# A change to a kernel

A Trainium2 kernel in Tile for eight cores. Each change is traced through the code before it is run; then its result is given, and at the end why.

## The inputs

From the reference program:

~~~python
kernel_name = 'mk_adj_ffn_d2_adj_256_ce8814'
~~~

The reference program's inputs, by name, type and shape, before any split over the cores:

~~~text
x: bfloat16 [2708, 256]
adj: bfloat16 [2708, 2708]
L0_gnn_weight: bfloat16 [256, 256]
L0_gnn_weight_u: bfloat16 [4, 64, 1]
L0_gnn_weight_v: bfloat16 [4, 64, 1]
L0_gnn_bias: bfloat16 [1, 256]
L0_gnn_proj_w: bfloat16 [256, 256]
L0_gnn_proj_b: bfloat16 [256]
L0_ffn_gate_w: bfloat16 [256, 16]
L0_ffn_gate_b: bfloat16 [16]
L0_ffn_w1: bfloat16 [16, 256, 512]
L0_ffn_b1: bfloat16 [16, 512]
L0_ffn_w2: bfloat16 [16, 512, 256]
L0_ffn_b2: bfloat16 [16, 256]
L0_ffn_gamma: bfloat16 [256]
L0_ffn_beta: bfloat16 [256]
L1_gnn_Wqkv: bfloat16 [256, 768]
L1_gnn_bqkv: bfloat16 [768]
L1_gnn_Wout: bfloat16 [256, 256]
L1_gnn_bout: bfloat16 [256]
L1_gnn_graph_bias: bfloat16 [1, 1, 1]
L1_ffn_ln_w: bfloat16 [256]
L1_ffn_ln_b: bfloat16 [256]
L1_ffn_W: bfloat16 [256, 256]
L1_ffn_b: bfloat16 [256]
~~~

## The kernel

This version passes the check below. Parts that the changes do not touch are left out, as marked.

~~~python
import contextlib
import math
import concourse.bass as bass
from concourse import mybir
from concourse.masks import make_identity
BF = mybir.dt.bfloat16
F16 = mybir.dt.float16
F32 = mybir.dt.float32
I32 = mybir.dt.int32
ALU = mybir.AluOpType
ACT = mybir.ActivationFunctionType
AX = mybir.AxisListType
GROUPS = [list(range(8))]
N = 2708
D = 256
BASE = 338
CH = 114
NK = 3
T = CH * NK
TP = 344
NT = 8 * NK
NN = 22
NF = 2688
H = 4
E = 16
EPS = 1e-5
ITERS = 30
LIMIT = 0
def input_shard_spec():
    return {}
def kernel(tc, ins, outs):
    nc = tc.nc
    out = outs[0]
    V, A, G, PE, SP = nc.vector, nc.scalar, nc.gpsimd, nc.tensor, nc.sync
    with contextlib.ExitStack() as es_, contextlib.ExitStack() as moe_stack, contextlib.ExitStack() as a_stack:
        cp = es_.enter_context(tc.sbuf_pool(name="const", bufs=1))
        wp = es_.enter_context(tc.sbuf_pool(name="work", bufs=2))
        mp = moe_stack.enter_context(tc.sbuf_pool(name="moe", bufs=1))
        apool = a_stack.enter_context(tc.sbuf_pool(name="front", bufs=1))
        def cst(shape, dtype, name):
            return cp.tile(shape, dtype, name=name)
        def front(shape, dtype, name):
            return apool.tile(shape, dtype, name=name)
        pid = SP.partition_id()
        x, adj = ins["x"], ins["adj"]
        W = front([128, 2, D], BF, "W")
        A.dma_start(out=W[:], in_=ins["L0_gnn_weight"][:].rearrange("(k p) d -> p k d", p=128))
# ... lines 48 to 52 left out
        A.dma_start(out=x_own[:], in_=x[bass.ds(A.partition_id() * BASE, T), :].rearrange("(k p) c -> p k c", p=CH))
        xT = front([128, 2, 2720], BF, "xT")
        xTe = front([128, 2, 16], BF, "xTe")
        SP.dma_start_transpose(out=xT[:, :, 0:1024], in_=x[0:1024, :])
        adjN = front([128, NN, 352], BF, "adjN")
        adjNe = front([128, NN - 1, 16], BF, "adjNe")
        SP.dma_start_transpose(out=adjN[:, 0:8, 0:336], in_=adj[bass.ds(pid * BASE, 336), 0:1024])
        SP.dma_start_transpose(out=adjNe[:], in_=adj[bass.ds(pid * BASE + T - 16, 16), 0:NF])
        SP.dma_start_transpose(out=xT[:, :, 1024:2704], in_=x[1024:2704, :])
        SP.dma_start_transpose(out=xTe[:], in_=x[2692:2708, :])
        SP.dma_start_transpose(out=adjN[:, 8:NN - 1, 0:336], in_=adj[bass.ds(pid * BASE, 336), 1024:NF])
        pT = front([128, 2, D], BF, "pT")
        SP.dma_start_transpose(out=pT[:], in_=ins["L0_gnn_proj_w"][:])
        fT = front([128, 2, D], BF, "fT")
        SP.dma_start_transpose(out=fT[:], in_=ins["L1_ffn_W"][:])
# ... lines 68 to 70 left out
        w1 = mp.tile([128, E, 2, 512], BF, name="w1")
# ... lines 72 to 74 left out
        SP.dma_start(out=wqkv[:], in_=ins["L1_gnn_Wqkv"][:].rearrange("(k p) d -> p k d", p=128))
        wout = cst([128, 2, D], BF, "wout")
        SP.dma_start(out=wout[:], in_=ins["L1_gnn_Wout"][:].rearrange("(k p) d -> p k d", p=128))
# ... lines 78 to 104 left out
        neghalf = cst([128, 1], F32, "neghalf")
# ... lines 106 to 116 left out
        G.dma_start(out=vecs[0:64, :], in_=ins["L0_ffn_b1"][:].rearrange("e (k p) -> (e k) p", p=128))
        G.dma_start(out=vecs[64:70, :], in_=ins["L1_gnn_bqkv"][:].rearrange("(k p) -> k p", p=128))
        G.dma_start(out=vecs[70:72, :], in_=ins["L1_ffn_ln_w"][:].rearrange("(k p) -> k p", p=128))
        G.dma_start(out=vecs[72:74, :], in_=ins["L1_ffn_ln_b"][:].rearrange("(k p) -> k p", p=128))
# ... lines 121 to 124 left out
        rows = cst([1, 4, D], BF, "rows")
        G.dma_start(out=rows[:, 0, :], in_=ins["L1_gnn_bout"][:].unsqueeze(0))
        G.dma_start(out=rows[:, 1, :], in_=ins["L1_ffn_b"][:].unsqueeze(0))
        G.dma_start(out=rows[:, 2, :], in_=ins["L1_gnn_bqkv"][512:768].unsqueeze(0))
        G.dma_start(out=rows[:, 3, 0:E], in_=ins["L0_ffn_gate_b"][:].unsqueeze(0))
        gb_in = cst([128, 1], BF, "gb_in")
        G.dma_start(out=gb_in[:], in_=ins["L1_gnn_graph_bias"][0, :, :].to_broadcast([128, 1]))
        gw = cst([128, 2, E], BF, "gw")
        G.dma_start(out=gw[:], in_=ins["L0_ffn_gate_w"][:].rearrange("(k p) e -> p k e", p=128))
        b2 = cst([E, D], BF, "b2")
        G.dma_start(out=b2[:], in_=ins["L0_ffn_b2"][:])
# ... lines 136 to 142 left out
        hot = mp.tile([E, E, 128], F16, name="hot")
# ... lines 144 to 147 left out
        with tc.psum_pool(name="ps0", bufs=1) as pp:
            def misc(shape, dtype=F32):
                return pp.tile(shape, dtype, name="misc", tag="misc", bufs=1)
            def center(src, dst_of):
                n = src.shape[2]
                for kc in range(2):
                    m = pp.tile([128, 512], F32, name="cen", tag="at", bufs=2)
                    for k2 in range(2):
                        lhs = cenf if src.dtype == F32 else cenm
                        PE.matmul(m[:, 0:n], lhsT=lhs[:, int(k2 != kc), :], rhs=src[:, k2, :],
                                  start=k2 == 0, stop=k2 == 1)
                    A.copy(dst_of(kc), m[:, 0:n])
            for n in range(18):
                wm = pp.tile([128, 512], F32, name="wm", tag="sp", bufs=2)
# ... lines 162 to 174 left out
            def squares(eng, a, b):
                eng.tensor_tensor(x2T[:, :, a:b], xT[:, :, a:b], xT[:, :, a:b], op=ALU.mult)
            def log_var(s, p, n, tag):
                m2 = wp.tile([p, n], F32, name="m2" + tag, tag="m2" + tag, bufs=1)
                V.tensor_tensor(m2[:], s[:, :, 8], s[:, :, 8], op=ALU.mult)
                vv = wp.tile([p, n], F32, name="vv" + tag, tag="vv" + tag, bufs=1)
                V.scalar_tensor_tensor(vv[:], s[:, :, 9], 1.0 / D, m2[:], op0=ALU.mult, op1=ALU.subtract)
                V.tensor_scalar(vv[:], vv[:], 0.0, None, op0=ALU.max)
                lv = wp.tile([p, n], F32, name="lv" + tag, tag="lv" + tag, bufs=1)
                A.activation(lv[:], vv[:], ACT.Ln, bias=epst[0:p])
                return lv
            def stats(a, b):
                sp_ = pp.tile([128, b - a, 16], F32, name="stp", tag="misc", bufs=1)
                for t in range(a, b):
                    p = min(128, N - t * 128)
                    for kc in range(2):
                        PE.matmul(sp_[0:p, t - a, 0:9], lhsT=xT[:, kc, t * 128:t * 128 + p], rhs=Wf[:, kc, 256:265],
                                  start=kc == 0, stop=kc == 1)
                    for kc in range(2):
                        PE.matmul(sp_[0:p, t - a, 9:10], lhsT=x2T[:, kc, t * 128:t * 128 + p], rhs=ones[:, 0:1],
                                  start=kc == 0, stop=kc == 1)
                return sp_
            def keep_stats(a, b, sp_):
                if b == NN:
                    V.tensor_copy(st[:, a:b - 1, :], sp_[:, 0:b - 1 - a, 0:10])
                    V.tensor_copy(st[0:20, b - 1, :], sp_[0:20, b - 1 - a, 0:10])
                else:
                    V.tensor_copy(st[:, a:b, :], sp_[:, :, 0:10])
            def support(t):
                p = min(128, N - t * 128)
                sp_ = pp.tile([128, D], F32, name="sp", tag="sp", bufs=2)
                for kc in range(2):
                    PE.matmul(sp_[0:p, :], lhsT=xT[:, kc, t * 128:t * 128 + p], rhs=Wf[:, kc, 0:D],
                              start=kc == 0, stop=kc == 1)
                A.copy(s_sb[0:p, t, :, 0:64], sp_[0:p, :].rearrange("p (h o) -> p h o", o=64))
            def factors(a, b, tag, lv):
                n = b - a
                rs = wp.tile([128, n], F32, name="rs" + tag, tag="rs" + tag, bufs=1)
                A.activation(rs[:], lv[:], ACT.Exp, scale=-0.5)
                rb = rs[:].unsqueeze(2).to_broadcast([128, n, 4])
                V.tensor_tensor(F1[:, a:b], st[:, a:b, 0:4], rb, op=ALU.mult)
                A.activation(q1[:, a:b], F1[:, a:b], ACT.Exp, scale=0.8)
                A.activation(s_sb[:, a:b, :, 64], F1[:, a:b], ACT.Exp, scale=0.2)
                V.tensor_tensor(C1[:, a:b], s_sb[:, a:b, :, 64], rb, op=ALU.mult)
            def scale_support(a, b):
                for t in range(a, b):
                    p = min(128, N - t * 128)
                    G.tensor_tensor(s_sb[0:p, t, :, 0:64], s_sb[0:p, t, :, 0:64],
                                    C1[0:p, t, :].unsqueeze(2).to_broadcast([p, H, 64]), op=ALU.mult)
            e_of = {}
            def spread(t):
                p = min(128, N - t * 128)
                e_ = wp.tile([128, H, TP], BF, name="e0", tag="big", bufs=3)
                for h in reversed(range(H)):
                    V.tensor_scalar(e_[0:p, h, :], r_bc[0:p, h, :], q1[0:p, t, h:h + 1], None, op0=ALU.max)
                e_of[t] = e_
            def attend(t, ahead=True):
                p = min(128, N - t * 128)
                if t not in e_of:
# ... lines 234 to 248 left out
            SPLIT = 8
# ... lines 250 to 252 left out
            for kc in range(2):
                tp = pp.tile([128, NK, CH], BF, name="tpx", tag="at", bufs=2)
# ... lines 255 to 258 left out
            fo = pp.tile([CH, NK, 16], F32, name="fo", tag="at", bufs=2)
# ... lines 260 to 274 left out
            if True:
                for k in range(NK):
                    dg = wp.tile([CH, H, CH], BF, name="dg", tag="dg", bufs=3)
                    V.tensor_tensor(dg[:], ident[0:CH, 0:CH].unsqueeze(1).to_broadcast([CH, H, CH]),
                                    rr[:, k, :].unsqueeze(2).to_broadcast([CH, H, CH]), op=ALU.mult)
                    rp = pp.tile([128, H, CH], F32, name="rp", tag="at", bufs=2)
# ... lines 281 to 291 left out
            for k in range(NK):
                a = pp.tile([128, H, 65], F32, name="acc%d" % k, tag="acc%d" % k)
# ... lines 294 to 311 left out
            def adj_t(t):
                c0 = BASE * (t // NK) + CH * (t % NK)
                at = pp.tile([CH, NK, CH], BF, name="at", tag="at", bufs=2)
                for k in range(NK):
                    PE.transpose(at[:, k, :], adj_sb[:, k, c0:c0 + CH], ident[0:CH, 0:CH])
                A.copy(adjT[:, t, :], at[:].rearrange("p k q -> p (k q)"))
# ... lines 318 to 334 left out
            at = pp.tile([20, NK, CH], BF, name="atl", tag="at", bufs=2)
# ... lines 336 to 359 left out
            rec = wp.tile([CH, NK, H], F32, name="rec", tag="rec", bufs=1)
# ... lines 361 to 367 left out
        def taker(pool, tags=None, **kw):
            def take(shape, dtype, name):
                if tags is None:
                    return pool.tile(shape, dtype, name=name, tag=name, **kw)
                tag, bufs = tags[name if name in tags else None]
                return pool.tile(shape, dtype, name=name, tag=tag, bufs=bufs)
            return take
        def row_stats(src, tag):
            p = src.shape[0]
            s6 = wp.tile([p, 6], F32, name="s6" + tag, tag="s6", bufs=4)
            mv = wp.tile([p, 2], F32, name="mv" + tag, tag="mv", bufs=4)
            V.bn_stats(out=s6[:], in_=src)
            V.bn_aggr(out=mv[:], in_=s6[:])
            lv = wp.tile([p, 1], F32, name="lv" + tag, tag="lvc", bufs=4)
            A.activation(lv[:], mv[:, 1:2], ACT.Ln, bias=epst[0:p])
            rs = wp.tile([p, 1], F32, name="rs" + tag, tag="rsc", bufs=4)
            A.activation(rs[:], lv[:], ACT.Exp, scale=-0.5)
            return mv[:, 0:1], rs[:]
        def layernorm_chunk(src, dst, tag):
            mean, rs = row_stats(src, tag)
            V.tensor_scalar(dst, src, mean, rs, op0=ALU.subtract, op1=ALU.mult)
        def chunk_T(pool, src, dst, k, copy):
            tp = pool([128, 2, CH], F16, "rt")
            for kc in range(2):
                PE.transpose(tp[:, kc, :], src[:, kc * 128:(kc + 1) * 128], id16[0:CH, 0:CH])
            copy(dst[:, :, k * CH:(k + 1) * CH], tp[:])
# ... lines 394 to 396 left out
        w2 = mp2.tile([128, E, 4, D], BF, name="w2")
        for e in range(0, E, 2):
            SP.dma_start(out=w2[:, e:e + 2], in_=ins["L0_ffn_w2"][e:e + 2].rearrange("e (k p) d -> p e k d", p=128))
        xn1 = mp2.tile([CH, NK, D], F16, name="xn1")
        x2 = mid.tile([CH, NK, D], F32, name="x2")
        x2h = mid.tile([CH, 2, NK, D], BF, name="x2h")
        xb2 = mid.tile([CH, NK, D], F16, name="xb2")
        xT2 = mid.tile([128, 2, T], F16, name="xT2")
        k_own = mid.tile([128, 2 * T], F16, name="k_own")
        xnT = mp2.tile([128, 2, T], F16, name="xnT")
        gT = mp2.tile([E, T], F16, name="gT")
        xb = mp2.tile([CH, NK, D], F32, name="xb")
        KW, VW = 2 * T, NK * H * 65
        qT = mid.tile([128, H, T], F16, name="qT")
        v_own = mid.tile([128, VW], F16, name="v_own")
        x4 = mid.tile([128, NK, D], BF, name="x4")
        H2 = [[mid.tile([128, 2, 128], F16, name="h2_%d_%d" % (k, b)) for b in range(2)] for k in range(NK)]
        def moe_prepare(alloc):
            gn = wp.tile([CH, NK, E], F16, name="gn", tag="gn", bufs=1)
            gtp = alloc([E, NK, CH], F16, "gtp")
            for k in range(NK):
# ... lines 418 to 423 left out
                ls = wp.tile([CH, E], F32, name="ls", tag="ls", bufs=3)
                V.tensor_copy(ls[:], lg[:])
                m8 = wp.tile([CH, 8], F32, name="m8", tag="m8", bufs=3)
                V.max(out=m8[:], in_=ls[:])
                nm = wp.tile([CH, 1], F32, name="nm", tag="nm", bufs=3)
                V.tensor_scalar(nm[:], m8[:, 0:1], -1.0, None, op0=ALU.mult)
                ge = wp.tile([CH, E], F32, name="ge", tag="ge", bufs=3)
                A.activation(ge[:], ls[:], ACT.Exp, bias=nm[:])
                gm = wp.tile([CH, E], F32, name="gm", tag="gm", bufs=3)
                gs = wp.tile([CH, 1], F32, name="gs", tag="gs", bufs=3)
# ... lines 434 to 440 left out
        def experts(pp, accm, beside):
            hms = {}
            for n in range(E + 1):
                if n < E:
                    hs = wp.tile([128, 4, T], BF, name="hs", tag="big", bufs=3)
                    hms[n] = wp.tile([128, 4, T], BF, name="hm", tag="bigm", bufs=3)
                    for f in range(4):
                        hp = pp.tile([128, T], F32, name="hp", tag="hp", bufs=4)
# ... lines 449 to 452 left out
                    gp = pp.tile([128, T], F32, name="gp", tag="gp", bufs=1)
                    PE.matmul(gp[:], lhsT=hot[:, n, :], rhs=gT[:], start=True, stop=True)
                    g_bc = wp.tile([128, T], BF, name="g_bc", tag="g_bc", bufs=3)
# ... lines 456 to 466 left out
        def residual(accm):
            for k in range(NK):
                PE.matmul(accm[k][:], lhsT=gT[:, k * CH:(k + 1) * CH], rhs=b2[:], start=True, stop=False,
                          skip_group_check=True)
                PE.matmul(accm[k][:], lhsT=id16[0:CH, 0:CH], rhs=xn1[:, k, :], start=False, stop=False,
                          skip_group_check=True)
        def experts_loop(take, accm):
            residual(accm)
            g_bc = wp.tile([128, T], BF, name="g_bcl", tag="g_bc", bufs=3)
            hs = wp.tile([128, 4, T], BF, name="hsl", tag="big", bufs=3)
            hm = wp.tile([128, 4, T], BF, name="hml", tag="bigm", bufs=3)
# ... lines 478 to 497 left out
        def count_ok(src, limit, n, name):
            p, m = src.shape
            sq = wp.tile([p, m], F32, name="sq" + name, tag="sq", bufs=1)
            V.tensor_tensor(sq[:], src, src, op=ALU.mult)
            V.tensor_scalar(sq[:], sq[:], limit * limit, None, op0=ALU.is_le)
            c = wp.tile([p, 1], F32, name="c" + name, tag="okc", bufs=2)
            V.tensor_reduce(c[:], sq[:], op=ALU.add, axis=AX.X)
            V.tensor_scalar(violations[0:p, n:n + 1], c[:], m - 0.5, None, op0=ALU.is_lt)
# ... lines 506 to 508 left out
        flags = cst([1, 2], I32, "flags")
        V.memset(violations[:], 0.0)
        V.memset(onesf[:], 1.0)
        def check(e, pp):
            if e < 8:
                vb = wp.tile([CH, 3 * T], BF, name="vb", tag="vb", bufs=1)
# ... lines 515 to 527 left out
            elif e == 13:
                raise_flag(0, bad[:, 1:2], pp.tile([128, T], F32, name="gp", tag="gp", bufs=1)[0:1, 0:1])
        def raise_flag(n, src, psum):
            PE.matmul(psum, lhsT=src, rhs=onesf[0:src.shape[0], :], start=True, stop=True)
            V.tensor_scalar(flags[:, n:n + 1], psum, 0.5, None, op0=ALU.is_gt)
        def general_layer0(take):
            with tc.sbuf_pool(name="gen0", bufs=1) as gp_:
                Wg = gp_.tile([128, 2, D], BF, name="Wg")
                SP.dma_start(out=Wg[:], in_=ins["L0_gnn_weight"][:].rearrange("(k p) d -> p k d", p=128))
                ag = gp_.tile([CH, N], BF, name="ag")
                f1d = nc.dram_tensor("f1d", [H, NN * 128], F32)
                for h in range(H):
                    SP.dma_start(out=f1d[h, :].rearrange("(t p) -> p t", p=128), in_=F1[:, :, h])
                sg = gp_.tile([128, NN, H, 65], BF, name="sg")
                V.memset(sg[:], 1.0)
                w = gp_.tile([CH, N], F32, name="wg")
                eg = gp_.tile([CH, N], BF, name="eg")
                eT = gp_.tile([128, NN, CH], BF, name="eT")
                mx = gp_.tile([CH, 1], F32, name="mxg")
                rg = gp_.tile([CH, 1], F32, name="rg")
                def supports(t, row, p):
                    xt = gp_.tile([128, D], BF, name="xt", tag="xt", bufs=2)
                    SP.dma_start(out=xt[0:p, :], in_=row)
                    mean, rs = row_stats(xt[0:p, :], "g")
                    xn = gp_.tile([128, D], F16, name="xng", tag="xng", bufs=2)
                    V.tensor_scalar(xn[0:p, :], xt[0:p, :], mean, rs, op0=ALU.subtract, op1=ALU.mult)
                    xr = gp_.tile([128, 2, 128], F16, name="xr", tag="xr", bufs=2)
# ... lines 555 to 600 left out
        accm = [pa.tile([CH, D], F32, name="accm%d" % k, tag="accm%d" % k) for k in range(NK)]
        with tc.psum_pool(name="ps3", bufs=1) as pp:
# ... lines 603 to 612 left out
            ET = mybir.EngineType
# ... lines 614 to 620 left out
        pp = stages.enter_context(tc.psum_pool(name="ps4", bufs=2))
        ordered = contextlib.ExitStack()
        ordered.enter_context(tc.manual_schedule(engines={ET.PE, ET.Activation, ET.DVE}))
        sb, sc_, kps = {}, {}, {}
        def spread_of(k, src, tag):
            s6 = wp.tile([CH, 6], F32, name="s6" + tag, tag="s6", bufs=4)
            mv = wp.tile([CH, 2], F32, name="mv" + tag, tag="mv_" + tag, bufs=3)
            V.bn_stats(out=s6[:], in_=src)
            V.bn_aggr(out=mv[:], in_=s6[:])
            return mv
        def rstd_of(mv, tag):
            lv = wp.tile([CH, 1], F32, name="lv" + tag, tag="lvc", bufs=4)
            A.activation(lv[:], mv[:, 1:2], ACT.Ln, bias=epst[0:CH])
            rs = wp.tile([CH, 1], F32, name="rs" + tag, tag="rs_" + tag, bufs=3)
            A.activation(rs[:], lv[:], ACT.Exp, scale=-0.5)
            return rs
        def after_experts(k):
            mv = spread_of(k, accm[k][:], "b")
            sb[k] = (mv, rstd_of(mv, "b"))
        def second_residual(k):
            mv, rs = sb[k]
            yn = wp.tile([CH, D], F32, name="yn", tag="big", bufs=3)
            V.scalar_tensor_tensor(yn[:], accm[k][:], mv[:, 0:1], bcd[:, 2, :], op0=ALU.subtract, op1=ALU.mult)
            V.scalar_tensor_tensor(x2[:, k, :], yn[:], rs[:], xb[:, k, :], op0=ALU.mult, op1=ALU.add)
            mv = spread_of(k, x2[:, k, :], "c")
            sc_[k] = (mv, rstd_of(mv, "c"))
        def normalize(k):
            mv, rs = sc_[k]
            nm = wp.tile([CH, 1], F32, name="nmc", tag="nmc", bufs=3)
            V.scalar_tensor_tensor(nm[:], mv[:, 0:1], -1.0, rs[:], op0=ALU.mult, op1=ALU.mult)
            A.activation(xb2[:, k, :], x2[:, k, :], ACT.Identity, scale=rs[:], bias=nm[:])
        def keys(k):
            chunk_T(taker(pp, bufs=1), xb2[:, k, :], xT2, k, A.copy)
            kps[k] = pp.tile([128, 2, CH], F32, name="kp", tag="kp")
            for m in range(2):
                for kc in range(2):
                    PE.matmul(kps[k][:, m, :], lhsT=wqkv[:, kc, (2 + m) * 128:(3 + m) * 128],
                              rhs=xT2[:, kc, k * CH:(k + 1) * CH], start=kc == 0, stop=kc == 1)
        def keep_keys(k):
            V.tensor_tensor(k_own[:].rearrange("p (m i) -> p m i", m=2)[:, :, k * CH:(k + 1) * CH], kps[k][:],
                            vt[:, 66:68].unsqueeze(2).to_broadcast([128, 2, CH]), op=ALU.add)
# ... lines 662 to 678 left out
        moe_stack.close()
        lp = es_.enter_context(tc.sbuf_pool(name="late", bufs=1))
        def cst(shape, dtype, name):
            return lp.tile(shape, dtype, name=name)
# ... lines 683 to 688 left out
        with tc.collective(replica_groups=GROUPS, shared_outs=[kall[:], vall[:]], sems=2) as cc:
            k_recv, v_recv = cc.sems
            cc.remote_dma_broadcast_einops(kall[:, :, 0:KW], k_own[:], remote_sem=k_recv, repeat="R p f -> S p R f")
            for k in range(NK):
                vp = pp.tile([CH, H, 64], F32, name="vp", tag="vp", bufs=2)
                vf = vp[:].rearrange("p h o -> p (h o)")
                for kc in range(2):
                    PE.matmul(vf, lhsT=xT2[:, kc, k * CH:(k + 1) * CH], rhs=wqkv[:, kc, 512:768],
                              start=kc == 0, stop=False)
                PE.matmul(vf, lhsT=ones[0:1, 0:CH], rhs=rows[:, 2, :], start=False, stop=True)
                o0 = k * H * 65
                V.tensor_copy(v_own[0:CH, o0:o0 + H * 65].rearrange("p (h o) -> p h o", o=65)[:, :, 0:64], vp[:])
            cc.remote_dma_broadcast_einops(vall[:], v_own[:], remote_sem=v_recv, repeat="R p f -> S p R f")
            for m in range(2):
                qp = pp.tile([128, T], F32, name="qp", tag="kp")
# ... lines 704 to 706 left out
                for n in range(2):
                    p0 = n * 64
                    A.activation(qT[p0:p0 + 64, 2 * m + n, :], qp[p0:p0 + 64, :], ACT.Identity,
                                 bias=vt[p0:p0 + 64, 64 + m:65 + m])
            ordered.close()
            cc.wait_inc(k_recv, 16, acquire=[kall[:]])
            cc.wait_inc(v_recv, 16, acquire=[vall[:]])
        stages.close()
        x3 = cst([CH, NK, D], F32, "x3")
        with tc.psum_pool(name="ps5", bufs=2) as pp:
            banks = []
            for k in range(2):
                a = pp.tile([128, 6, 65], F32, name="bank%d" % k, tag="bank%d" % k, bufs=1)
                PE.matmul(a[:].rearrange("p a b -> p (a b)"), lhsT=zeros[0:CH, 0:128], rhs=zeros[0:CH, 0:390],
                          start=True, stop=False, skip_group_check=True)
                banks.append(a)
            def acc1(k, h):
                return banks[(k * H + h) // 6][:, (k * H + h) % 6, :]
            units = [(t, h) for t in range(NT) for h in range(H)]
            groups = [units[n:n + 3] for n in range(0, len(units), 3)]
            ready = {}
            def scores(gi):
                grp = groups[gi]
                sp_ = pp.tile([128, 3, 512], F32, name="s1", tag="s1")
                for n, (t, h) in enumerate(grp):
                    r, k = divmod(t, NK)
                    c0 = (h // 2) * T + k * CH
                    PE.matmul(sp_[:, n, 0:T], lhsT=kall[:, r, c0:c0 + 128], rhs=qT[:, h, :], start=True, stop=True)
                es = wp.tile([CH, 3, T], BF, name="es", tag="big", bufs=3)
                A.activation(es[:], sp_[0:CH, :, 0:T], ACT.Exp, scale=0.125)
                em = em1[gi % 3]
                ev = em[:, 0:3 * T].rearrange("p (n i) -> p n i", i=T)
                n = 0
                while n < 3:
                    m = n
                    while m < 3 and grp[m][0] == grp[n][0]:
                        m += 1
                    V.tensor_tensor(ev[:, n:m, :], es[:, n:m, :],
                                    adjT[:, grp[n][0], :].unsqueeze(1).to_broadcast([CH, m - n, T]), op=ALU.mult)
                    n = m
                ready[gi] = em
            def values(gi):
                em = ready.pop(gi)
                for n, (t, h) in enumerate(groups[gi]):
                    r, kt = divmod(t, NK)
                    o0 = kt * H * 65 + h * 65
                    for k in range(NK):
                        c0 = n * T + k * CH
                        PE.matmul(acc1(k, h), lhsT=em[:, c0:c0 + 128], rhs=vall[0:CH, r, o0:o0 + 65],
                                  start=False, stop=t == NT - 1, skip_group_check=True)
            ET = mybir.EngineType
            with tc.manual_schedule(engines={ET.PE, ET.Activation, ET.DVE}):
# ... lines 759 to 764 left out
            o1 = cst([CH, NK, D], F16, "o1")
            rec = wp.tile([CH, NK * H], F32, name="rec1", tag="rec1", bufs=1)
            for b in range(2):
                V.reciprocal(rec[:, b * 6:b * 6 + 6], banks[b][0:CH, :, 64])
            o1f = o1[:].rearrange("p k (h o) -> p (k h) o", o=64)
            for b in range(2):
                V.tensor_tensor(o1f[:, b * 6:b * 6 + 6, :], banks[b][0:CH, :, 0:64],
                                rec[:, b * 6:b * 6 + 6].unsqueeze(2).to_broadcast([CH, 6, 64]), op=ALU.mult)
            tc.keep_in_program_order(A.preload_act_table_set("silu_and_others"))
        xn3 = cst([CH, NK, D], F16, "xn3")
        s6d = cst([CH, NK, 6], F32, "s6d")
        mvd = cst([CH, NK, 2], F32, "mvd")
        oT = cst([128, 2, T], F16, "oT")
        rsd = cst([CH, NK], F32, "rsd")
        vd = cst([CH, NK], F32, "vd")
        def project_out(pp):
            for k in range(NK):
                chunk_T(taker(pp, bufs=2), o1[:, k, :], oT, k, A.copy)
                op_ = pp.tile([CH, D], F32, name="op", tag="op", bufs=3)
                PE.matmul(op_[:], lhsT=ones[0:1, 0:CH], rhs=rows[:, 0, :], start=True, stop=False)
                for n in range(2):
                    PE.matmul(op_[:], lhsT=ident[0:CH, 0:CH], rhs=x2h[:, n, k, :], start=False, stop=False)
                for kc in range(2):
                    PE.matmul(op_[:], lhsT=oT[:, kc, k * CH:(k + 1) * CH], rhs=wout[:, kc, :],
                              start=False, stop=kc == 1)
                V.bn_stats(out=s6d[:, k, :], in_=op_[:])
                A.copy(x3[:, k, :], op_[:])
                V.bn_aggr(out=mvd[:, k, :], in_=s6d[:, k, :])
                V.tensor_scalar(vd[:, k:k + 1], mvd[:, k, 1:2], EPS, None, op0=ALU.add)
                G.tensor_tensor(rsd[:, k:k + 1], vd[:, k:k + 1], neghalf[0:CH], op=ALU.pow)
                V.tensor_scalar(xn3[:, k, :], x3[:, k, :], mvd[:, k, 0:1], rsd[:, k:k + 1],
                                op0=ALU.subtract, op1=ALU.mult)
        def general_layer1(pp):
            with tc.sbuf_pool(name="gen1", bufs=1) as gp_:
                am = gp_.tile([CH, 8, T], BF, name="am")
                keep = gp_.tile([CH, 8, T], BF, name="keep")
                V.memset(keep[:], 1.0)
                euler = gp_.tile([CH, 8], F32, name="euler")
                V.memset(euler[:], math.e)
                V.memset(keep[:, 1:8, 0:4], 0.0)
                m01 = gp_.tile([CH, 8, T], BF, name="m01b")
                gbm = gp_.tile([CH, 8, T], F32, name="gbm")
                low = gp_.tile([CH, 8, T], F32, name="low")
                sc = gp_.tile([CH, 8, T], F32, name="scg")
                pg = gp_.tile([CH, 8, T], BF, name="pg")
                pT_ = gp_.tile([CH, NT, CH], BF, name="pTg")
                mx = gp_.tile([CH, 1], F32, name="mxh")
                rg = gp_.tile([CH, 1], F32, name="rgh")
                with tc.For_i(0, NK, 1) as k:
                    for r in range(8):
                        SP.dma_start(out=am[:, r, :], in_=adj[bass.ds(pid * BASE + k * CH, CH), r * BASE:r * BASE + T])
                    V.tensor_scalar(m01[:], am[:], 0.0, None, op0=ALU.not_equal)
                    V.tensor_scalar(gbm[:], am[:], gb_bc[0:CH], None, op0=ALU.mult)
                    V.tensor_scalar(low[:], m01[:], -1.0, 1e9, op0=ALU.add, op1=ALU.mult)
                    with tc.For_i(0, H // 2, 1) as h2:
                        for hl in range(2):
                            for r in range(8):
                                ps = pp.tile([CH, T], F32, name="scp", tag="scp", bufs=1)
                                PE.matmul(ps[:], lhsT=qT[:].rearrange("p h i -> p (h i)")
                                          [:, bass.ds(h2 * 2 * T + k * CH + hl * T, CH)],
                                          rhs=kall[:, r, bass.ds(h2 * T, T)], start=True, stop=True)
                                V.scalar_tensor_tensor(sc[:, r, :], ps[:], 0.125, gbm[:, r, :],
                                                       op0=ALU.mult, op1=ALU.add)
                            V.tensor_tensor(sc[:], sc[:], m01[:], op=ALU.mult)
                            V.tensor_tensor(sc[:], sc[:], low[:], op=ALU.add)
                            V.tensor_reduce(mx[:], sc[:].rearrange("p r i -> p (r i)"), op=ALU.max, axis=AX.X)
                            V.tensor_scalar(sc[:], sc[:], mx[:], None, op0=ALU.subtract)
                            G.tensor_tensor(sc[:], euler[:].unsqueeze(2).to_broadcast([CH, 8, T]), sc[:], op=ALU.pow)
                            V.tensor_tensor(pg[:], sc[:], keep[:], op=ALU.mult)
                            for t0 in range(0, NT, 8):
                                tp = pp.tile([CH, 8, CH], BF, name="tph", tag="tph", bufs=1)
                                for t in range(t0, t0 + 8):
                                    r, kt = divmod(t, NK)
                                    PE.transpose(tp[:, t - t0, :], pg[:, r, kt * CH:(kt + 1) * CH], ident[0:CH, 0:CH])
                                V.tensor_copy(pT_[:, t0:t0 + 8, :], tp[:])
                            ac = pp.tile([CH, 65], F32, name="ach", tag="ach", bufs=1)
                            for t in range(NT):
                                r, kt = divmod(t, NK)
                                PE.matmul(ac[:], lhsT=pT_[:, t, :],
                                          rhs=vall[0:CH, r, bass.ds(h2 * 130 + (kt * H + hl) * 65, 65)],
                                          start=t == 0, stop=t == NT - 1)
                            V.reciprocal(rg[:], ac[:, 64:65])
                            V.tensor_scalar(o1[:].rearrange("p k c -> p (k c)")
                                            [:, bass.ds(k * D + h2 * 128 + hl * 64, 64)], ac[:, 0:64], rg[:], None,
                                            op0=ALU.mult)
        with tc.psum_pool(name="ps6", bufs=1) as pp:
            project_out(pp)
            inside = wp.tile([CH, NK * H], F32, name="inside", tag="inside", bufs=1)
            V.tensor_scalar(inside[:], rec[:], 1e25, None, op0=ALU.is_le)
            V.scalar_tensor_tensor(inside[:], rec[:], 1e-30, inside[:], op0=ALU.is_ge, op1=ALU.mult)
            V.tensor_reduce(violations[0:CH, 13:14], inside[:], op=ALU.add, axis=AX.X)
            V.scalar_tensor_tensor(bad[0:CH, 0:1], violations[0:CH, 13:14], NK * H - 0.5, bad[0:CH, 0:1],
                                   op0=ALU.is_lt, op1=ALU.add)
            raise_flag(1, bad[0:CH, 0:1], pp.tile([CH, 65], F32, name="ach", tag="ach")[0:1, 0:1])
            with tc.If(nc.values_load(flags[0:1, 1:2], min_val=0, max_val=1) > LIMIT):
                general_layer1(pp)
                project_out(pp)
        G.tensor_tensor(x3[:], x3[:], bpbc[:].unsqueeze(1).to_broadcast([CH, NK, D]), op=ALU.add)
        every = cst([128, 8, NK, D], BF, "every")
        ones16 = cst([1, 128], F16, "ones16")
        V.memset(ones16[:], 1.0)
        ZB = [cst([CH + 1, D], F16, "zb%d" % k) for k in range(NK)]
        DG = [cst([CH + 1, CH], F16, "dgk%d" % k) for k in range(NK)]
        idC = cst([CH, CH], F16, "idC")
        V.tensor_scalar(idC[:], ident[0:CH, 0:CH], float(D), None, op0=ALU.mult)
        for k in range(NK):
            SP.dma_start(out=ZB[k][CH:CH + 1, :], in_=bprow[:])
            SP.dma_start(out=DG[k][CH:CH + 1, :], in_=ones16[0:1, 0:CH])
        ET = mybir.EngineType
        LAST = ITERS * NK
        with tc.psum_pool(name="ps7", bufs=1) as pp, tc.manual_schedule(engines={ET.PE, ET.Activation, ET.DVE, ET.Pool}):
            grs, ys, rss, zzs = {}, {}, {}, {}
            def h2_of(m):
                return H2[m % NK][(m // NK) % 2]
            def gram(m, kc):
                if kc == 0:
                    grs[m] = pp.tile([128, 128], F32, name="gr", tag="gr")
                h2 = h2_of(m)
                PE.matmul(grs[m][:, 0:CH + 2], lhsT=h2[:, kc, :], rhs=h2[:, kc, 0:CH + 2], start=kc == 0, stop=kc == 1)
            def project(m, kc):
                if kc == 0:
                    zzs[m] = pp.tile([128, D], F32, name="zz", tag="zz")
                PE.matmul(zzs[m][:], lhsT=h2_of(m)[:, kc, :], rhs=Gc[:, kc, :], start=kc == 0, stop=kc == 1)
            for n in range(-2, LAST + 1):
                a, b, c = n, n - 1, n - 2
                run_a, run_b, run_c = 0 <= a < LAST, -NK <= b < LAST - NK, -NK <= c < LAST - NK
                if run_c:
                    th = wp.tile([128, 2, CH], F16, name="th", tag="th", bufs=4)
# ... lines 893 to 901 left out
                if run_a:
                    project(a, 1)
                    gr = grs[a]
                    s2 = wp.tile([CH, 1], F32, name="s2", tag="s2", bufs=6)
                    V.tensor_scalar(s2[:], gr[0:CH, CH:CH + 1], gr[0:CH, CH + 1:CH + 2], EPS * D * D,
                                    op0=ALU.mult, op1=ALU.add)
                if run_b and b >= 0:
                    A.mul(DG[b % NK][0:CH, :], idC[:], rss[b][:])
                if run_a:
                    tt = wp.tile([CH, CH], F32, name="tt", tag="tt", bufs=3)
                    ex = wp.tile([CH, 1], F32, name="ex", tag="ex", bufs=6)
                    V.tensor_tensor_reduce(out=tt[:], in0=gr[0:CH, 0:CH], in1=idC[:], scale=1.0, scalar=s2[:],
                                           op0=ALU.mult, op1=ALU.add, accum_out=ex[:])
                    rss[a] = wp.tile([CH, 1], F32, name="rs7", tag="rs7", bufs=6)
                    G.tensor_tensor(rss[a][:], ex[:], neghalf[0:CH], op=ALU.pow)
                    if a < LAST - NK:
                        V.tensor_copy(ZB[a % NK][0:CH, :], zzs[a][0:CH, :])
                    else:
                        k = a % NK
                        rs2 = wp.tile([CH, 1], F32, name="rs2", tag="rs2", bufs=3)
                        V.tensor_scalar(rs2[:], rss[a][:], float(D), None, op0=ALU.mult)
                        V.scalar_tensor_tensor(x4[0:CH, k, :], zzs[a][0:CH, :], rs2[:], x3[:, k, :],
                                               op0=ALU.mult, op1=ALU.add)
                if run_b:
                    k = b % NK
                    ys[b] = [pp.tile([128, CH], F32, name="y%d" % kc, tag="y%d_%d" % (k, kc)) for kc in range(2)]
                    for kc in range(2):
                        if b >= 0:
                            PE.matmul(ys[b][kc][:], lhsT=ZB[k][:, kc * 128:(kc + 1) * 128], rhs=DG[k][:],
                                      start=True, stop=False, skip_group_check=True)
                        else:
                            PE.matmul(ys[b][kc][:], lhsT=xn3[:, k, kc * 128:(kc + 1) * 128], rhs=id16[0:CH, 0:CH],
                                      start=True, stop=False, skip_group_check=True)
                if run_c:
                    for kc in range(2):
                        A.activation(h2_of(c + NK)[:, kc, 0:CH], ys[c][kc][:], ACT.Silu)
                    gram(c + NK, 0)
        with tc.collective(replica_groups=GROUPS, shared_outs=[every[:]], sems=1) as cc:
            (recv,) = cc.sems
            cc.remote_dma_broadcast_einops(every[:].rearrange("p r k c -> p r (k c)"), x4[:].rearrange("p k c -> p (k c)"),
                                           remote_sem=recv, repeat="R p f -> S p R f")
            cc.wait_inc(recv, 16, acquire=[every[:]])
        o3 = out[0:8 * BASE, :].rearrange("(r q) c -> q r c", q=BASE)
        for k in range(NK):
            n = min(CH, BASE - k * CH)
            SP.dma_start(out=o3[k * CH:k * CH + n, :, :], in_=every[0:n, :, k, :])
        SP.dma_start(out=out[8 * BASE:N, :], in_=every[BASE - 2 * CH:CH, 7, 2, :])
~~~

## The check

Each version is built for the chip and then run in the instruction-level simulator with its race detector on. The run must end, and the outputs must be finite and agree with the reference within bounds. A version can fail by a data race, a semaphore race, a deadlock, NaN or inf, wrong values, a read of memory that it has not written, or a refusal by the build. The simulator fills memory that was never written with NaN and refuses most reads of bytes that still belong to an earlier tile. Tile gives a tile its slot at its first write; tiles of one tag take their slots in the order in which the code first writes them, while other ready work may be reordered; a deadlock over slots is found when the kernel is built.

## Change 1, to the kernel above

~~~diff
--- before.py
+++ after.py
@@ -713,7 +713,9 @@
             cc.wait_inc(v_recv, 16, acquire=[vall[:]])
         stages.close()
         x3 = cst([CH, NK, D], F32, "x3")
-        with tc.psum_pool(name="ps5", bufs=2) as pp:
+        tail = contextlib.ExitStack()
+        pp = tail.enter_context(tc.psum_pool(name="ps5", bufs=1))
+        if True:
             banks = []
             for k in range(2):
                 a = pp.tile([128, 6, 65], F32, name="bank%d" % k, tag="bank%d" % k, bufs=1)
@@ -727,7 +729,7 @@
             ready = {}
             def scores(gi):
                 grp = groups[gi]
-                sp_ = pp.tile([128, 3, 512], F32, name="s1", tag="s1")
+                sp_ = ps.tile([128, 3, 512], F32, name="s1", tag="s1", bufs=2)
                 for n, (t, h) in enumerate(grp):
                     r, k = divmod(t, NK)
                     c0 = (h // 2) * T + k * CH
@@ -755,45 +757,39 @@
                         PE.matmul(acc1(k, h), lhsT=em[:, c0:c0 + 128], rhs=vall[0:CH, r, o0:o0 + 65],
                                   start=False, stop=t == NT - 1, skip_group_check=True)
             ET = mybir.EngineType
-            with tc.manual_schedule(engines={ET.PE, ET.Activation, ET.DVE}):
+            with tc.psum_pool(name="ps5s", bufs=2) as ps, tc.manual_schedule(engines={ET.PE, ET.Activation, ET.DVE}):
                 for gi in range(len(groups)):
                     scores(gi)
                     if gi > 1:
                         values(gi - 2)
                 for gi in range(len(groups) - 2, len(groups)):
                     values(gi)
-            o1 = cst([CH, NK, D], F16, "o1")
-            rec = wp.tile([CH, NK * H], F32, name="rec1", tag="rec1", bufs=1)
-            for b in range(2):
-                V.reciprocal(rec[:, b * 6:b * 6 + 6], banks[b][0:CH, :, 64])
-            o1f = o1[:].rearrange("p k (h o) -> p (k h) o", o=64)
-            for b in range(2):
-                V.tensor_tensor(o1f[:, b * 6:b * 6 + 6, :], banks[b][0:CH, :, 0:64],
-                                rec[:, b * 6:b * 6 + 6].unsqueeze(2).to_broadcast([CH, 6, 64]), op=ALU.mult)
-            tc.keep_in_program_order(A.preload_act_table_set("silu_and_others"))
         xn3 = cst([CH, NK, D], F16, "xn3")
         s6d = cst([CH, NK, 6], F32, "s6d")
         mvd = cst([CH, NK, 2], F32, "mvd")
         oT = cst([128, 2, T], F16, "oT")
         rsd = cst([CH, NK], F32, "rsd")
         vd = cst([CH, NK], F32, "vd")
-        def project_out(pp):
-            for k in range(NK):
-                chunk_T(taker(pp, bufs=2), o1[:, k, :], oT, k, A.copy)
-                op_ = pp.tile([CH, D], F32, name="op", tag="op", bufs=3)
-                PE.matmul(op_[:], lhsT=ones[0:1, 0:CH], rhs=rows[:, 0, :], start=True, stop=False)
-                for n in range(2):
-                    PE.matmul(op_[:], lhsT=ident[0:CH, 0:CH], rhs=x2h[:, n, k, :], start=False, stop=False)
-                for kc in range(2):
-                    PE.matmul(op_[:], lhsT=oT[:, kc, k * CH:(k + 1) * CH], rhs=wout[:, kc, :],
-                              start=False, stop=kc == 1)
-                V.bn_stats(out=s6d[:, k, :], in_=op_[:])
-                A.copy(x3[:, k, :], op_[:])
-                V.bn_aggr(out=mvd[:, k, :], in_=s6d[:, k, :])
-                V.tensor_scalar(vd[:, k:k + 1], mvd[:, k, 1:2], EPS, None, op0=ALU.add)
-                G.tensor_tensor(rsd[:, k:k + 1], vd[:, k:k + 1], neghalf[0:CH], op=ALU.pow)
-                V.tensor_scalar(xn3[:, k, :], x3[:, k, :], mvd[:, k, 0:1], rsd[:, k:k + 1],
-                                op0=ALU.subtract, op1=ALU.mult)
+        ops = {}
+        def bias_and_residual(pp, k):
+            ops[k] = pp.tile([CH, D], F32, name="op%d" % k, tag="op%d" % k)
+            PE.matmul(ops[k][:], lhsT=ones[0:1, 0:CH], rhs=rows[:, 0, :], start=True, stop=False)
+            for n in range(2):
+                PE.matmul(ops[k][:], lhsT=ident[0:CH, 0:CH], rhs=x2h[:, n, k, :], start=False, stop=False)
+        def project_out(pp, k):
+            chunk_T(taker(pp, bufs=2), o1[:, k, :], oT, k, A.copy)
+            for kc in range(2):
+                PE.matmul(ops[k][:], lhsT=oT[:, kc, k * CH:(k + 1) * CH], rhs=wout[:, kc, :],
+                          start=False, stop=kc == 1)
+            A.copy(x3[:, k, :], ops[k][:])
+        def moments_out(k):
+            V.bn_stats(out=s6d[:, k, :], in_=ops[k][:])
+            V.bn_aggr(out=mvd[:, k, :], in_=s6d[:, k, :])
+            V.tensor_scalar(vd[:, k:k + 1], mvd[:, k, 1:2], EPS, None, op0=ALU.add)
+            G.tensor_tensor(rsd[:, k:k + 1], vd[:, k:k + 1], neghalf[0:CH], op=ALU.pow)
+        def normalize_out(k):
+            V.tensor_scalar(xn3[:, k, :], x3[:, k, :], mvd[:, k, 0:1], rsd[:, k:k + 1],
+                            op0=ALU.subtract, op1=ALU.mult)
         def general_layer1(pp):
             with tc.sbuf_pool(name="gen1", bufs=1) as gp_:
                 am = gp_.tile([CH, 8, T], BF, name="am")
@@ -819,7 +815,7 @@
                     with tc.For_i(0, H // 2, 1) as h2:
                         for hl in range(2):
                             for r in range(8):
-                                ps = pp.tile([CH, T], F32, name="scp", tag="scp", bufs=1)
+                                ps = pp.tile([CH, T], F32, name="scp", tag="ach", bufs=1)
                                 PE.matmul(ps[:], lhsT=qT[:].rearrange("p h i -> p (h i)")
                                           [:, bass.ds(h2 * 2 * T + k * CH + hl * T, CH)],
                                           rhs=kall[:, r, bass.ds(h2 * T, T)], start=True, stop=True)
@@ -832,7 +828,7 @@
                             G.tensor_tensor(sc[:], euler[:].unsqueeze(2).to_broadcast([CH, 8, T]), sc[:], op=ALU.pow)
                             V.tensor_tensor(pg[:], sc[:], keep[:], op=ALU.mult)
                             for t0 in range(0, NT, 8):
-                                tp = pp.tile([CH, 8, CH], BF, name="tph", tag="tph", bufs=1)
+                                tp = pp.tile([CH, 8, CH], BF, name="tph", tag="ach", bufs=1)
                                 for t in range(t0, t0 + 8):
                                     r, kt = divmod(t, NK)
                                     PE.transpose(tp[:, t - t0, :], pg[:, r, kt * CH:(kt + 1) * CH], ident[0:CH, 0:CH])
@@ -847,20 +843,48 @@
                             V.tensor_scalar(o1[:].rearrange("p k c -> p (k c)")
                                             [:, bass.ds(k * D + h2 * 128 + hl * 64, 64)], ac[:, 0:64], rg[:], None,
                                             op0=ALU.mult)
-        with tc.psum_pool(name="ps6", bufs=1) as pp:
-            project_out(pp)
+        o1 = cst([CH, NK, D], F16, "o1")
+        rec = cst([CH, NK * H], F32, "rec1")
+        o1f = o1[:].rearrange("p k (h o) -> p (k h) o", o=64)
+        pp = tail.enter_context(tc.psum_pool(name="ps6", bufs=1, reuse_waits="tile"))
+        with tc.manual_schedule(engines={ET.PE, ET.Activation, ET.DVE}):
+            for k in range(2):
+                bias_and_residual(pp, k)
+            A.preload_act_table_set("silu_and_others")
+            for b in range(2):
+                bs = slice(b * 6, b * 6 + 6)
+                V.reciprocal(rec[:, bs], banks[b][0:CH, :, 64])
+                V.tensor_tensor(o1f[:, bs, :], banks[b][0:CH, :, 0:64],
+                                rec[:, bs].unsqueeze(2).to_broadcast([CH, 6, 64]), op=ALU.mult)
             inside = wp.tile([CH, NK * H], F32, name="inside", tag="inside", bufs=1)
             V.tensor_scalar(inside[:], rec[:], 1e25, None, op0=ALU.is_le)
             V.scalar_tensor_tensor(inside[:], rec[:], 1e-30, inside[:], op0=ALU.is_ge, op1=ALU.mult)
             V.tensor_reduce(violations[0:CH, 13:14], inside[:], op=ALU.add, axis=AX.X)
             V.scalar_tensor_tensor(bad[0:CH, 0:1], violations[0:CH, 13:14], NK * H - 0.5, bad[0:CH, 0:1],
                                    op0=ALU.is_lt, op1=ALU.add)
+            project_out(pp, 0)
+            bias_and_residual(pp, 2)
             raise_flag(1, bad[0:CH, 0:1], pp.tile([CH, 65], F32, name="ach", tag="ach")[0:1, 0:1])
-            with tc.If(nc.values_load(flags[0:1, 1:2], min_val=0, max_val=1) > LIMIT):
-                general_layer1(pp)
-                project_out(pp)
+            redo = nc.values_load(flags[0:1, 1:2], min_val=0, max_val=1)
+            moments_out(0)
+            project_out(pp, 1)
+            project_out(pp, 2)
+            normalize_out(0)
+        with tc.If(redo > LIMIT):
+            general_layer1(pp)
+            for k in range(NK):
+                bias_and_residual(pp, k)
+                project_out(pp, k)
+            moments_out(0)
+            normalize_out(0)
+        with tc.manual_schedule(engines={ET.PE, ET.Activation, ET.DVE}):
+            moments_out(1)
+            moments_out(2)
+            normalize_out(1)
+            normalize_out(2)
+        tail.close()
         G.tensor_tensor(x3[:], x3[:], bpbc[:].unsqueeze(1).to_broadcast([CH, NK, D]), op=ALU.add)
-        every = cst([128, 8, NK, D], BF, "every")
+        every = [cst([128, 8, D], BF, "every%d" % k) for k in range(NK)]
         ones16 = cst([1, 128], F16, "ones16")
         V.memset(ones16[:], 1.0)
         ZB = [cst([CH + 1, D], F16, "zb%d" % k) for k in range(NK)]
@@ -936,13 +960,14 @@
                     for kc in range(2):
                         A.activation(h2_of(c + NK)[:, kc, 0:CH], ys[c][kc][:], ACT.Silu)
                     gram(c + NK, 0)
-        with tc.collective(replica_groups=GROUPS, shared_outs=[every[:]], sems=1) as cc:
-            (recv,) = cc.sems
-            cc.remote_dma_broadcast_einops(every[:].rearrange("p r k c -> p r (k c)"), x4[:].rearrange("p k c -> p (k c)"),
-                                           remote_sem=recv, repeat="R p f -> S p R f")
-            cc.wait_inc(recv, 16, acquire=[every[:]])
         o3 = out[0:8 * BASE, :].rearrange("(r q) c -> q r c", q=BASE)
+        with tc.collective(replica_groups=GROUPS, shared_outs=[t[:] for t in every], sems=NK) as cc:
+            for k in range(NK):
+                cc.remote_dma_broadcast_einops(every[k][:], x4[:, k, :], remote_sem=cc.sems[k],
+                                               repeat="R p f -> S p R f")
+            for k in range(NK):
+                cc.wait_inc(cc.sems[k], 16, acquire=[every[k][:]])
         for k in range(NK):
             n = min(CH, BASE - k * CH)
-            SP.dma_start(out=o3[k * CH:k * CH + n, :, :], in_=every[0:n, :, k, :])
-        SP.dma_start(out=out[8 * BASE:N, :], in_=every[BASE - 2 * CH:CH, 7, 2, :])
+            SP.dma_start(out=o3[k * CH:k * CH + n, :, :], in_=every[k][0:n, :, :])
+        SP.dma_start(out=out[8 * BASE:N, :], in_=every[2][BASE - 2 * CH:CH, 7, :])
~~~

### Trace

1. The hunks in order.
 - Scores pools: `ps5` moves onto the `tail` stack with bufs=1, and `s1` moves to a new pool `ps5s` with bufs=2.
 - The block that forms `o1` and `rec` moves down, and `rec` becomes a `cst` tile.
 - `project_out` is split into `bias_and_residual`, `project_out(pp, k)`, `moments_out` and `normalize_out`. They share a Python dict `ops`, with tags `op0`, `op1`, `op2`.
 - In `general_layer1`, the tags `scp` and `tph` become `ach`.
 - The driver section opens `ps6` on `tail` with `reuse_waits="tile"`. It has two manual-schedule blocks with the `If` between them, and `values_load` moves in front of the `If`.
 - `every` becomes three tiles. The last collective sends three pieces on three semaphores, and the output DMAs read `every[k]`.

2. PSUM space during the scores. `bank0` and `bank1` hold 6*65*4 = 1560 bytes each, so one bank each. `s1` is 3*512*4 = 6144 bytes, three banks, times 2 = 6. The sum is 8, and the Trainium skill's PSUM page gives 8 banks per partition. It fits exactly.

3. PSUM space after `ps5s` closes. `ps5` keeps 2 banks. `ps6` has `op0`, `op1`, `op2` (256*4 = 1024 bytes, one bank each), `rt` with bufs=2 (2*114*2 = 456 bytes, one bank each) and `ach`. That is 3 + 2 + 1 = 6, and 8 in all. The largest tile under `ach` is `tph`, 8*114*2 = 1824 bytes, within 2048. It fits.

4. Can the `ach` tiles block each other? In `general_layer1`, each `ps` is read by `V.scalar_tensor_tensor` before the next `ps` is written. Each `tp` is copied to `pT_` before the next, and `ac` comes after the last `tp`. The flag's tile is last read by `V.tensor_scalar(flags...)`, before the `If`. One slot is enough.

5. Does the first ordered block of the driver deadlock? PE runs the three opening matmuls of `op0`, the same of `op1`, the two transposes of chunk 0, the `wout` matmuls, the three of `op2`, and the flag matmul. The transposes wait on `o1`, which V writes after the last `values`. V then makes `inside` and `bad`, and PE's flag matmul waits on `bad`. V's write of `flags` waits on that matmul, and the load of `redo` follows. ACT's work before the load is the preload, the copy of `rt` and the copy of `x3[:, 0]`, all fed by earlier PE work. No cycle appears.

6. Accumulation. `op0` and `op1` are opened with `start=True` and closed later with `stop=kc == 1`, while other groups run between. Each tag has its own bank, and the skill says `first_mm` clears bits over only the bank it writes. No partial sum is lost. In the added lines GpSimd's `tensor_tensor` touches `vd`, `rsd` and `neghalf` only, all in SBUF. The bn_stats and copy of one `op` tile are reads by two engines of one bank, which the tracked accesses of that tile order.

7. The `If`, first for chunk 0. Before it, `project_out(pp, 0)`, `moments_out(0)` and `normalize_out(0)` use the first `ops[0]`. Inside, `bias_and_residual(pp, k)` rebinds the entry by `ops[k] = pp.tile(...)`, and `moments_out(0)` with `normalize_out(0)` follow in the same body. Chunk 0 therefore never reads a tile of the body from outside it.

8. Now chunks 1 and 2. Before the `If`, `project_out(pp, 1)` and `project_out(pp, 2)` write the first `ops[1]` and `ops[2]`, and ACT copies them to `x3`. Those copies are their last accesses in the code. The body of the `If` is traced by Python whether or not the chip will take it, so after tracing, `ops[1]` and `ops[2]` name the second tiles. After the `If`, `moments_out(1)` issues `V.bn_stats(out=s6d[:, k, :], in_=ops[k][:])`. Which tile is read? It is the second one, whose only writes are the matmuls inside the body.

9. Is the body run? It is taken only when `redo > LIMIT`, that is flag 1 is set. `flags[:, 1:2]` comes from `bad[:, 0:1]`: the count over `rec` against 11.5, plus earlier counts formed in `check`, which is partly left out. The body is named as the general path and is guarded by range checks, so ordinary drawn inputs are expected to skip it.

10. With the body skipped, what holds the bytes? Tag `op1` has one slot, so the second tile gets the bank of the first. That bank still carries the first tile's finished sums, and the numbers would be right. But no instruction that ran wrote the second tile: its opening matmul with `start=True` is in the skipped body. The bytes still belong to the first `op1` tile, and the read goes through the second. The simulator refuses such a read. The same holds for `op2`. No line between the `If` and `moments_out(1)` writes either tile.

11. Could the previous version have had this? Its `project_out` made `op_`, read it by `bn_stats` and finished it in the same call, inside the body. Of what `project_out` wrote, only `x3` and `xn3` crossed the `If`, and these are persistent tiles. The crossing of a PSUM tile is new.

12. The last collective. `every[k]` is [128, 8, 256] and `x4[:, k, :]` is [128, 256], matching `R p f -> S p R f`. Each piece has its own semaphore, waited to 16 before its tile is read. The output reads n = 114, 114, 110 rows of 8 blocks. The tail reads rows 110 to 113 of block 7 of chunk 2, which are rows 2704 to 2707. Size is unchanged: 3*8*256*2 = 12288 bytes. Who writes rows 114 to 127 of `x4` is not printed, and the send covered them before too. These lines close.

13. Names. `ps` in `scores` is bound by the `with` before the first call, `o1` and `rec` before `project_out` runs, and `ET` above. `project_out(pp, k)` takes its pool as a parameter. The meaning of `reuse_waits="tile"` is not shown, so nothing is rested on it.

14. Weighing. Spaces, order, tags and the collective hold. The one fault is the `bn_stats` of `ops[1]` after a skipped `If`: values correct in the bank, tile identity wrong. It is certain on every schedule once the body is skipped. What stays open is whether the simulator's ownership follows the tile name when slots coincide. The forecast is a refused read of bytes that still hold the earlier `op1` tile's data.

Verdict before the run: it reads memory that it has not written, or goes out of bounds (chance of passing: 27 in 100).

### Result

The version read memory that it had not written, or went out of bounds.

~~~text
concourse.bass_interp.WorkerFailure: Worker process crashed during simulation: 1 (exit code 1), 2 (exit code 1), 3 (exit code 1), 4 (exit code 1), 5 (exit code 1), 6 (exit code 1), 7 (exit code 1), 8 (exit code 1)
Worker 1 raised RuntimeError: Attempt to read data for psum tensor op1_3320 (id: 283) accessed memory that's potentially conflicting with
- op1_3019 (line 775, id: 251)
(The other workers' errors are in this exception's `raised`, and on stderr.)
~~~

## Trying a fix

Steps 8 and 10 found it: `op1_3320` is the tile that `ops[1]` names after the body, and `op1_3019` the earlier one in its bank. The moments must read data written on both paths; persistent `x3` is, and chunk 2 is mended too.

~~~diff
--- before.py
+++ after.py
@@ -784,5 +784,5 @@
             A.copy(x3[:, k, :], ops[k][:])
         def moments_out(k):
-            V.bn_stats(out=s6d[:, k, :], in_=ops[k][:])
+            V.bn_stats(out=s6d[:, k, :], in_=x3[:, k, :])
             V.bn_aggr(out=mvd[:, k, :], in_=s6d[:, k, :])
             V.tensor_scalar(vd[:, k:k + 1], mvd[:, k, 1:2], EPS, None, op0=ALU.add)
~~~

`x3[:, k, :]` holds the fp32 copy of the same sums, written before the `If` and again in its body, so no `op` tile crosses the join. VectorE now waits for ACT's copy, which earlier PE work feeds, so no cycle arises; `x3` gains `bpbc` only afterwards. Shapes, slots and PSUM totals stay. The remaining risk is a second fault in the three-piece collective, which the stopped run may not have reached; its rows and counts look right. Chance of passing: 86 in 100.

The patched version passed the check.

The pass bears the cause out and shows that the collective holds in this check; the patched version was not run on a chip. The patch cures the fault: no `op` tile is read across the join. It gives up taking the moments straight from PSUM, so `V.bn_stats` now needs ACT's copy into `x3`. Calling `moments_out(1)` and `moments_out(2)` both before the `If` and in its body would be another repair; it was not tried.

## Why change 1 failed

Rule, from the message and the stated check: the simulator refuses most reads of bytes that still belong to another tile, so bytes are to be read through the tile that owns them. Python traces the body of the `If` whatever the flag will be, so a name rebound there points to the new tile afterwards. Had the body run on that core, its opening matmul would have written the second tile before the read, so the body was skipped. Before the change each `op_` was made and read within one call of `project_out`, and only persistent tiles crossed the `If`.

On a chip, with the body skipped, the one slot would likely still hold the first `op1` sums, finished by `project_out(pp, 1)`; the second tile's matmuls would not run. The read would then return the right numbers, so only the checker objects. Whether the second tile's semaphore waits would also hold on that path is not shown; not run.

The trace in hindsight. Steps 8 and 10 decided it.

Steps 1, 5 and 7 each have a slip that does not touch the forecast: `normalize_out` does not use the dict `ops`, the preload is not fed by PE work, and `normalize_out(0)` reads `x3`, `mvd` and `rsd`, not `ops[0]`. Recounted: 2 + 6 = 8 banks during the scores; 2 + 3 + 2 + 1 = 8 with `ps6`; 1824 bytes for `tph`; 12288 bytes for the three `every` tiles; rows 2704 to 2707.

The result settles step 14's doubt: ownership follows the tile, even when the slot is the same. Step 9 rested on the left-out `check` for the flag; the read of the first tile's bytes fits a skipped body. The failing run stopped at this read, but the patched version, which keeps the collective and `reuse_waits="tile"`, passed the check.

To carry over. When a tile held by a Python name or a dict entry is read after a `tc.If`, check whether the body rebinds that name or entry to a new tile: the later read must name a tile that was written on the skipped path too.
